# A change to a kernel

A Trainium2 kernel in raw Bass. Each change is traced through the code before it is run; then its result is given, and at the end why.

## The inputs

From the reference program:

~~~python
kernel_name = 'mk_vit_tower_cls_d1_tok_img1024_r4_246f59'
~~~

The reference program's inputs, by name, type and shape:

~~~text
x: float32 [32, 128, 128, 3]
cls_tok: float32 [1, 1, 256]
L0_tok_W: float32 [768, 256]
L0_attn_in_proj_w: float32 [768, 256]
L0_attn_in_proj_b: float32 [768]
L0_attn_out_w: float32 [256, 256]
L0_attn_out_b: float32 [256]
L0_ffn_w_gate: float32 [704, 256]
L0_ffn_w_up: float32 [704, 256]
L0_ffn_w_down: float32 [256, 704]
~~~

## The kernel

This version passes the check below.

~~~python
from contextlib import ExitStack
import concourse.bass as bass
from concourse import mybir
ALU = mybir.AluOpType
ACT = mybir.ActivationFunctionType
F32 = mybir.dt.float32
F32R = mybir.dt.float32r
U32 = mybir.dt.uint32
X = mybir.AxisListType.X
P = 128
B = 32
D = 256
T = 65
NP_TOK = T - 1
F = 768
TILES = B * NP_TOK // P
KG = 32
KIND = P // KG
BLOCKS = (512, 256)
UNROLL = 4
QUADS = 4
QW = TILES // QUADS * D
QT = TILES // QUADS
HEADS = 16
HD = D // HEADS
TOPK = 20
I = 704
IC = [(c, min(P, I - c)) for c in range(0, I, P)]
FB = 16
MIDS = (0.25, 0.75, 1.25, 1.75, 2.5, 3.5, 5.0)
HI = 0xFFFFF000
EPS = 1e-5
def build_vit(nc, xT, cls_tok, w_tok, in_wT, in_b, in_bT, out_wT, out_b, w_gate, w_up, w_down,
              feature_masks, earlier, head_mask, identity, out):
    with ExitStack() as ctx:
        def sb(name, shape, dt=F32):
            return ctx.enter_context(nc.sbuf_tensor(name, shape, dt))
        def sem(name):
            return ctx.enter_context(nc.semaphore(name))
        W8 = B * D
        NG = F // KG
        QUAD_SET = QUADS * QW
        with ExitStack() as chain_ctx:
            def chain_sb(name, shape, dt=F32):
                return chain_ctx.enter_context(nc.sbuf_tensor(name, shape, dt))
            sums = chain_sb("sums", [P, 3 * QUAD_SET])
            total, first, acc = (sums[:, n * QUAD_SET:(n + 1) * QUAD_SET].rearrange("p (q n) -> p q n", q=QUADS)
                                 for n in range(3))
            wraw, wup = (sums[:, n * NG * D:(n + 1) * NG * D].rearrange("p (g n) -> p g n", g=NG) for n in range(2))
            acc_high, acc_low, total_high, less_total_low = (
                chain_sb(name, [P, QUADS, QW], F32R) for name in ("acc_high", "acc_low", "total_high", "less_total_low"))
            raw, halves = (chain_sb(name, [P, B * NP_TOK])[:, :] for name in ("raw", "halves"))
        work = sb("work", [P, 4 * W8])
        psum = ctx.enter_context(nc.psum_tensor("psum", [P, 8, 512], F32))
        ident = sb("ident", [P, P])
        weights = sb("weights", [P, 3 * 2 * D + 2 * D + 4 * I + len(IC) * D])
        ident_r = sb("ident_r", [P, P], F32R)
        less_ident = sb("less_ident", [P, P], F32R)
        tok_split = sb("tok_split", [P, B * NP_TOK], F32R)
        wsplit = weights[:, 0:NG * D].rearrange("p (g n) -> p g n", g=NG)
        wrow = sb("wrow", [P, UNROLL, 2 * D], F32R)
        masks = sb("masks", [P, 2, KG])
        def rows(k):
            return work[0:T, k * W8:(k + 1) * W8].rearrange("p (b n) -> p b n", b=B)
        H, XN, T1, T2 = rows(0), rows(1), rows(2), rows(3)
        small = sb("small", [P, 18, B])
        sm = lambda k: small[0:T, k, :]
        lanes = sb("lanes", [P, B * 16])
        wq = weights[:, 0:1536].rearrange("p (a n) -> p a n", a=2)
        wo = weights[:, 1536:2048].rearrange("p (a n) -> p a n", a=2)
        wgu = weights[:, 2048:2048 + 4 * I].rearrange("p (w a n) -> p w a n", w=2, a=2)
        wd = weights[:, 2048 + 4 * I:].rearrange("p (c n) -> p c n", c=len(IC))
        in_bias = sb("in_bias", [P, 6])
        row_bias = sb("row_bias", [1, 2, D])
        ones = sb("ones", [P, T])
        hmask = sb("hmask", [P, 8])
        sems = {}
        def S(name):
            if name not in sems:
                sems[name] = sem(name)
            return sems[name]
        GROUPS = [n // KG for n in BLOCKS]
        PER_GROUP = KG // UNROLL
        NSTEP = UNROLL * QUADS
        LAG = 3
        BANKS = QT * D // 512
        def steps(eng, blk, slot, turn_done=lambda group: None):
            g0, n = sum(GROUPS[:blk]), GROUPS[blk]
            def one(group, ramp, final=False):
                for s in range(NSTEP):
                    slot(group, 0, s, True, lambda n: s >= n or not ramp)
                if not final:
                    turn_done(group)
                with eng.Fori(1, PER_GROUP) as turn:
                    for s in range(NSTEP):
                        slot(group, turn, s, True, lambda n: True)
            final = blk == len(GROUPS) - 1
            one(g0, True)
            with eng.Fori(1, n - final) as g:
                one(g + g0, False)
            if final:
                one(g0 + n - 1, False, True)
            for s in range(LAG):
                slot(g0 + n - 1, PER_GROUP, s, False, lambda n: s < n)
        def opens(turn, s):
            return isinstance(turn, int) and turn == 0 and s < QUADS
        def in_turns(eng, front, back):
            front(0, 0)
            with eng.Fori(0, B // 2 - 1) as pairs:
                for p in range(2):
                    front(pairs * 2 + (p + 1), 1 - p)
                    back(pairs * 2 + p, p)
            front(B - 1, 1)
            back(B - 2, 0)
            back(B - 1, 1)
        at = [0]
        def scratch(parts, *shape):
            n = 1
            for x in shape:
                n *= x
            v = work[0:parts, at[0]:at[0] + n]
            at[0] += n
            assert at[0] <= 4 * W8
            if len(shape) == 2:
                v = v.rearrange("p (a b) -> p a b", a=shape[0])
            if len(shape) == 3:
                v = v.rearrange("p (a b c) -> p a b c", a=shape[0], b=shape[1])
            return v
        def pair(parts, *shape):
            return [scratch(parts, *shape) for _ in range(2)]
        at[0] = 2 * W8
        xb, xbT = pair(T, D), pair(P, 2, T)
        shared = at[0]
        qT, kT, kM = pair(P, 2, T), pair(P, 2, T), pair(P, 2, 8, T)
        vS, cn, cT = pair(T, D), pair(T, D), pair(P, 2, T)
        sc, pT = pair(T, HEADS, T), pair(T, HEADS, T)
        mx, den, rden = pair(T, HEADS), pair(T, HEADS), pair(T, HEADS)
        at[0] = shared
        gate, hid = pair(T, I), pair(T, I)
        qa, qc = pair(T, I), pair(T, I)
        hT, bmax = pair(P, len(IC), T), pair(T, 2, I // FB)
        ffn_out = pair(T, D)
        at[0] = 2 * W8
        wld, wa, wc = (scratch(P, 1536) for _ in range(3))
        wmax = scratch(P, 2, 96)
        at[0] = 2 * W8
        earl, gt, eq = (scratch(B, T, T) for _ in range(3))
        tokE = sb("tokE", [B, 3, T])
        block = ctx.enter_context(nc.Block())
        @block.sync
        def _(sp):
            for j in range(KIND):
                sp.dma_start(wraw[KG * j:KG * (j + 1), :, :],
                             w_tok.rearrange("(g k) n -> k g n", k=KG)).then_inc(S("w_dma"), 16)
            sp.dma_start(masks[:, :, :], feature_masks).then_inc(S("const_dma"), 16)
            sp.dma_start(ident[:, :], identity).then_inc(S("const_dma"), 16)
            sp.dma_start(hmask[:, :], head_mask).then_inc(S("const_dma"), 16)
            sp.dma_start(in_bias[:, :], in_bT).then_inc(S("const_dma"), 16)
            sp.dma_start(row_bias[:, 0, :], in_b[2 * D:3 * D].rearrange("(a n) -> a n", a=1)).then_inc(S("const_dma"), 16)
            sp.dma_start(row_bias[:, 1, :], out_b.rearrange("(a n) -> a n", a=1)).then_inc(S("const_dma"), 16)
            g0 = 0
            for n in GROUPS:
                with sp.Fori(0, n) as g:
                    sp.wait_ge(S("raw_free"), g + (g0 + 1))
                    for j in range(KIND):
                        sp.dma_start(raw[KG * j:KG * (j + 1), :],
                                     xT[bass.ds((g + g0) * KG, KG), :]).then_inc(S("raw_dma"), 16)
                g0 += n
            sp.wait_ge(S("tokens_done"), 1)
            t = acc.rearrange("p q (t n) -> p (q t) n", n=D)
            for half in range(2):
                sp.dma_start(H[0:NP_TOK, half:B:2, :],
                             t[NP_TOK * half:NP_TOK * (half + 1), :, :]).then_inc(S("h_dma"), 16)
            sp.dma_start(H[NP_TOK:T, :, :], cls_tok[0].unsqueeze(1).to_broadcast([1, B, D])).then_inc(S("h_dma"), 16)
            sp.dma_start(wq[:, :, :], in_wT.rearrange("(a p) n -> p a n", p=P)).then_inc(S("h_dma"), 16)
            sp.dma_start(wo[:, :, :], out_wT.rearrange("(a p) n -> p a n", p=P)).then_inc(S("h_dma"), 16)
            for w, src in enumerate((w_gate, w_up, w_down)):
                sp.wait_ge(S("wld_free"), w + 1)
                if w < 2:
                    d3 = wld.rearrange("p (c n) -> p c n", c=len(IC))
                    sp.dma_start(d3[:, 0:5, :], src[0:5 * P, :].rearrange("(c p) n -> p c n", p=P)).then_inc(S("wld_dma"), 16)
                    sp.dma_start(d3[0:I - 5 * P, 5, :], src[5 * P:I, :]).then_inc(S("wld_dma"), 16)
                else:
                    sp.dma_start(wld[:, 0:2 * I].rearrange("p (a n) -> p a n", a=2),
                                 src.rearrange("(a p) n -> p a n", p=P)).then_inc(S("wld_dma"), 32)
            sp.wait_ge(S("lanes_free"), 1)
            sp.dma_start(earl[:, :, :], earlier).then_inc(S("earl_dma"), 16)
            sp.wait_ge(S("f_added"), B)
            o = out.rearrange("b t n -> t b n")
            sp.dma_start(o[0:1, :, :], H[NP_TOK:T, :, :]).then_inc(S("out_dma"), 16)
            sp.dma_start(o[1:T, :, :], H[0:NP_TOK, :, :]).then_inc(S("out_dma"), 16)
            sp.wait_ge(S("out_dma"), 32)
        def attention_act(act):
            with act.Fori(0, B // 2) as pairs:
                for p in range(2):
                    b = pairs * 2 + p
                    act.wait_ge(S(f"a_start{p}"), pairs + 1)
                    act.activation(xb[p], XN[:, bass.ds(b, 1), :].rearrange("p a n -> p (a n)"),
                                   ACT.Copy).then_inc(S("a_x"), 1)
                for p in range(2):
                    act.wait_ge(S("a_qkv"), pairs * 2 + (p + 1))
                    for o in range(2):
                        act.activation(qT[p][:, o, :], psum[:, 4 * p, o * T:(o + 1) * T], ACT.Identity,
                                       bias=in_bias[:, o:o + 1])
                        act.activation(kT[p][:, o, :], psum[:, 4 * p, (2 + o) * T:(3 + o) * T], ACT.Identity,
                                       bias=in_bias[:, 2 + o:3 + o])
                    act.activation(vS[p], psum[0:T, 4 * p + 1, 0:D], ACT.Copy).then_inc(S("a_kv"), 1)
                for p in range(2):
                    act.wait_ge(S("a_sub"), pairs * 2 + (p + 1))
                    act.activation(sc[p], sc[p], ACT.Exp, scale=float(HD) ** -0.5).then_inc(S("a_exp"), 1)
                for p in range(2):
                    act.wait_ge(S("a_pt"), pairs * 2 + (p + 1))
                    act.activation(pT[p].rearrange("p (g h) t -> p g (h t)", g=4), psum[0:T, 4 * p:4 * p + 4, 0:4 * T],
                                   ACT.Copy).then_inc(S("a_ptc"), 1)
        def ffn_act(act):
            def front(b, p):
                act.activation(xb[p], XN[:, bass.ds(b, 1), :].rearrange("p a n -> p (a n)"), ACT.Copy).then_inc(S("f_x"), 1)
                act.wait_ge(S("f_xt"), b + 1)
                act.activation(xbT[p].rearrange("p a t -> p (a t)"), psum[:, 4 * p, 0:2 * T], ACT.Copy).then_inc(S("f_xtc"), 1)
                act.wait_ge(S("f_gu"), b + 1)
                act.activation(gate[p].rearrange("p (a n) -> p a n", a=2), psum[0:T, 4 * p + 1:4 * p + 3, 0:I // 2],
                               ACT.Silu).then_inc(S("f_silu"), 1)
            def back(b, p):
                act.wait_ge(S("f_ht"), b + 1)
                act.activation(hT[p][:, 0:5, :], psum[:, 4 * p + 1, 0:5 * T].rearrange("p (c t) -> p c t", c=5), ACT.Copy)
                act.activation(hT[p][0:I - 5 * P, 5, :], psum[0:I - 5 * P, 4 * p + 1, 5 * T:6 * T],
                               ACT.Copy).then_inc(S("f_htc"), 1)
                act.wait_ge(S("f_o"), b + 1)
                act.activation(ffn_out[p], psum[0:T, 4 * p + 2, 0:D], ACT.Copy).then_inc(S("f_oc"), 1)
            act.wait_ge(S("ffn_rows"), 1)
            in_turns(act, front, back)
        @block.scalar
        def _(act):
            act.wait_ge(S("w_split"), 4)
            act.wait_ge(S("const_dma"), 96)
            def slot(group, turn, s, new, back_n):
                i, q = (group * PER_GROUP + turn) * NSTEP + s, s % QUADS
                if new and q == 0:
                    for part in range(2):
                        ins = act.activation(wrow[:, s // QUADS, part * D:(part + 1) * D],
                                             wsplit[:, bass.ds(group, 1), :].rearrange("p a n -> p (a n)"),
                                             ACT.Copy, scale=masks[:, part, bass.ds(turn * UNROLL + s // QUADS, 1)])
                    ins.then_inc(S("row_ready"), 1)
                if new:
                    act.wait_ge(S("acc_ready"), i + (1 + 4 * blk))
                    if opens(turn, s):
                        act.wait_ge(S("split_dve"), group + 1)
                        part = slice(q * QT * P, (q + 1) * QT * P)
                        act.activation(tok_split[:, part], halves[:, part], ACT.Copy).then_inc(S("quad_split"), 1)
                    act.activation(acc_high[:, q, :], acc[:, q, :], ACT.Copy).then_inc(S("high_ready"), 1)
                if back_n(1):
                    act.wait_ge(S("total_ready"), i)
                    p = (s - 1) % QUADS
                    act.activation(total_high[:, p, :], total[:, p, :], ACT.Copy).then_inc(S("total_high_ready"), 1)
            for blk in range(len(GROUPS)):
                steps(act, blk, slot)
            for k in range(3):
                act.wait_ge(S("sqrt_in"), k + 1)
                act.activation(sm(1), sm(0), ACT.Sqrt).then_inc(S("sqrt_out"), 1)
                if k == 1:
                    attention_act(act)
            ffn_act(act)
        @block.gpsimd
        def _(pool):
            def slot(group, turn, s, new, back_n):
                if not new:
                    return
                i, q = (group * PER_GROUP + turn) * NSTEP + s, s % QUADS
                pool.wait_ge(S("high_ready"), i + 1)
                pool.tensor_tensor(acc_low[:, q, :], acc[:, q, :], acc_high[:, q, :], ALU.subtract).then_inc(S("low_ready"), 1)
            for blk in range(len(GROUPS)):
                steps(pool, blk, slot)
        @block.tensor
        def _(pe):
            pe.wait_ge(S("ident_ready"), 2)
            def bank(s, n):
                return psum[:, (s % QUADS) * BANKS + n, :]
            def products(s, part, start, stop):
                for t in range(QT):
                    q = s % QUADS
                    last = pe.matmul(bank(s, t // 2)[:, (t % 2) * D:(t % 2 + 1) * D],
                                     tok_split[:, (q * QT + t) * P:(q * QT + t + 1) * P],
                                     wrow[:, s // QUADS % UNROLL, part * D:(part + 1) * D],
                                     start=(start and t % 2 == 0), stop=(stop and t % 2 == 1), skip_group_check=True)
                return last
            def add(s, eye, operand, start=False):
                for n in range(BANKS):
                    pe.matmul(bank(s, n), eye[:, :], operand[:, s % QUADS, n * 512:(n + 1) * 512],
                              start=start, stop=False, skip_group_check=True)
            def slot(group, turn, s, new, back_n):
                i = (group * PER_GROUP + turn) * NSTEP + s
                if new:
                    if s % QUADS == 0:
                        pe.wait_ge(S("row_ready"), (group * PER_GROUP + turn) * UNROLL + (s // QUADS + 1))
                    if opens(turn, s):
                        pe.wait_ge(S("quad_split"), group * QUADS + (s + 1))
                    pe.wait_ge(S("acc_ready"), i + (1 + 4 * blk))
                    products(s, 0, True, True).then_inc(S("products"), 1)
                if back_n(2):
                    pe.wait_ge(S("total_high_ready"), i - 1)
                    add(s - 2, ident_r, acc_high, start=True)
                    add(s - 2, less_ident, total_high)
                    products(s - 2, 0, False, False)
                    pe.wait_ge(S("total_low_ready"), i - 1)
                    add(s - 2, ident_r, less_total_low)
                    pe.wait_ge(S("low_ready"), i - 1)
                    add(s - 2, ident_r, acc_low)
                    products(s - 2, 1, False, True).then_inc(S("rest_ready"), 1)
            for blk in range(len(GROUPS)):
                steps(pe, blk, slot)
            for w in range(3):
                pe.wait_ge(S("w_quant"), w + 1)
                if w < 2:
                    v = wld.rearrange("p (c n) -> p c n", c=len(IC))
                    for a in range(2):
                        for c, (_, m) in enumerate(IC):
                            last = pe.transpose(psum[:, a * 2 + c // 4, (c % 4) * P:(c % 4) * P + m],
                                                v[0:m, c, a * P:(a + 1) * P], ident[0:m, 0:m])
                else:
                    v = wld[:, 0:2 * I].rearrange("p (a n) -> p a n", a=2)
                    for c, (o, m) in enumerate(IC):
                        for a in range(2):
                            last = pe.transpose(psum[0:m, c // 2, (c % 2) * D + a * P:(c % 2) * D + (a + 1) * P],
                                                v[:, a, o:o + m], ident[:, :])
                last.then_inc(S("w_turned"), 1)
            pe.wait_ge(S("energy"), 1)
            pe.transpose(psum[0:B, 0, 0:T], sm(4), ident[0:T, 0:T]).then_inc(S("energy_t"), 1)
            pe.wait_ge(S("picked"), 1)
            pe.transpose(psum[0:T, 1, 0:B], tokE[:, 2, :], ident[0:B, 0:B]).then_inc(S("picked_t"), 1)
            for r in range(2):
                pe.wait_ge(S("banks_read"), r + 1)
                for n in range(8):
                    last = pe.matmul(psum[0:T, n, :], ones[0:T, :],
                                     XN.rearrange("p b n -> p (b n)")[:, (8 * r + n) * 512:(8 * r + n + 1) * 512],
                                     start=True, stop=True)
                last.then_inc(S("mean_sum"), 1)
            with pe.Fori(0, B // 2) as pairs:
                for p in range(2):
                    pe.wait_ge(S("a_x"), pairs * 2 + (p + 1))
                    for a in range(2):
                        last = pe.transpose(psum[:, 4 * p + 3, a * T:(a + 1) * T], xb[p][:, a * P:(a + 1) * P], ident[0:T, 0:T])
                    last.then_inc(S("a_xt"), 1)
                for p in range(2):
                    pe.wait_ge(S("a_xtc"), pairs * 2 + (p + 1))
                    for o in range(4):
                        for a in range(2):
                            pe.matmul(psum[:, 4 * p, o * T:(o + 1) * T], wq[:, a, o * P:(o + 1) * P], xbT[p][:, a, :],
                                      start=(a == 0), stop=(a == 1))
                    v = psum[0:T, 4 * p + 1, 0:D]
                    for a in range(2):
                        pe.matmul(v, xbT[p][:, a, :], wq[:, a, 2 * D:3 * D], start=(a == 0), stop=False)
                    pe.matmul(v, ones[0:1, :], row_bias[:, 0, :], start=False, stop=True).then_inc(S("a_qkv"), 1)
                for p in range(2):
                    pe.wait_ge(S("a_km"), pairs * 2 + (p + 1))
                    for g in range(4):
                        last = pe.matmul(psum[0:T, 4 * p + g, 0:4 * T], qT[p][:, g // 2, :],
                                         kM[p][:, g // 2, (g % 2) * 4:(g % 2) * 4 + 4, :].rearrange("p h t -> p (h t)"),
                                         start=True, stop=True)
                    last.then_inc(S("a_sc"), 1)
                for p in range(2):
                    pe.wait_ge(S("a_exp"), pairs * 2 + (p + 1))
                    for h in range(HEADS):
                        last = pe.transpose(psum[0:T, 4 * p + h // 4, (h % 4) * T:(h % 4 + 1) * T], sc[p][:, h, :],
                                            ident[0:T, 0:T])
                    last.then_inc(S("a_pt"), 1)
                for p in range(2):
                    pe.wait_ge(S("a_ptc"), pairs * 2 + (p + 1))
                    for h in range(HEADS):
                        last = pe.matmul(psum[0:T, 4 * p, h * HD:(h + 1) * HD], pT[p][:, h, :], vS[p][:, h * HD:(h + 1) * HD],
                                         start=True, stop=True)
                    last.then_inc(S("a_pv"), 1)
                for p in range(2):
                    pe.wait_ge(S("a_cn"), pairs * 2 + (p + 1))
                    for a in range(2):
                        last = pe.transpose(psum[:, 4 * p + 1, a * T:(a + 1) * T], cn[p][:, a * P:(a + 1) * P], ident[0:T, 0:T])
                    last.then_inc(S("a_ct"), 1)
                for p in range(2):
                    pe.wait_ge(S("a_ctc"), pairs * 2 + (p + 1))
                    o = psum[0:T, 4 * p + 2, 0:D]
                    for a in range(2):
                        pe.matmul(o, cT[p][:, a, :], wo[:, a, :], start=(a == 0), stop=False)
                    pe.matmul(o, ones[0:1, :], row_bias[:, 1, :], start=False, stop=True).then_inc(S("a_o"), 1)
            def front(b, p):
                pe.wait_ge(S("f_x"), b + 1)
                for a in range(2):
                    last = pe.transpose(psum[:, 4 * p, a * T:(a + 1) * T], xb[p][:, a * P:(a + 1) * P], ident[0:T, 0:T])
                last.then_inc(S("f_xt"), 1)
                pe.wait_ge(S("f_xtc"), b + 1)
                pe.wait_ge(S("f_oc"), b + 1)
                for w, n in ((0, 0), (0, 1), (1, 0), (1, 1)):
                    for a in range(2):
                        last = pe.matmul(psum[0:T, 4 * p + (1 + 2 * w + n) % 4, 0:I // 2], xbT[p][:, a, :],
                                         wgu[:, w, a, n * (I // 2):(n + 1) * (I // 2)], start=(a == 0), stop=(a == 1))
                last.then_inc(S("f_gu"), 1)
            def back(b, p):
                pe.wait_ge(S("f_q"), b + 1)
                for c, (o, m) in enumerate(IC):
                    last = pe.transpose(psum[0:m, 4 * p + 1, c * T:(c + 1) * T], hid[p][:, o:o + m], ident[0:T, 0:T])
                last.then_inc(S("f_ht"), 1)
                pe.wait_ge(S("f_htc"), b + 1)
                for c, (_, m) in enumerate(IC):
                    last = pe.matmul(psum[0:T, 4 * p + 2, 0:D], hT[p][0:m, c, :], wd[0:m, c, :],
                                     start=(c == 0), stop=(c == len(IC) - 1))
                last.then_inc(S("f_o"), 1)
            in_turns(pe, front, back)
        @block.vector
        def _(dve):
            count = [0]
            def link(ins):
                count[0] += 1
                ins.then_inc(S("vec"), 1)
                dve.wait_ge(S("vec"), count[0])
            dve.sem_inc(S("raw_free"), 1)
            dve.wait_ge(S("const_dma"), 96)
            dve.tensor_copy(ident_r[:, :], ident[:, :]).then_inc(S("ident_ready"), 1)
            dve.tensor_scalar(less_ident[:, :], ident[:, :], -1.0, None, ALU.mult).then_inc(S("ident_ready"), 1)
            dve.wait_ge(S("w_dma"), 64)
            link(dve.tensor_scalar(wup.bitcast(U32), wraw.bitcast(U32), HI, None, ALU.bitwise_and))
            for j in range(KIND):
                r = slice(KG * j, KG * (j + 1))
                if j % 2 == 0:
                    dve.tensor_copy(wsplit[r], wup[r]).then_inc(S("w_split"), 1)
                else:
                    dve.tensor_tensor(wsplit[r], wraw[r], wup[r], ALU.subtract).then_inc(S("w_split"), 1)
            dve.wait_ge(S("w_split"), 4)
            def rest(s):
                b = s % QUADS * BANKS
                return psum[:, b:b + BANKS, :]
            def banks(v, s):
                return v[:, s % QUADS, :].rearrange("p (k n) -> p k n", n=512)
            def slot(group, turn, s, new, back_n):
                i = (group * PER_GROUP + turn) * NSTEP + s
                q = s % QUADS
                if back_n(3):
                    dve.wait_ge(S("rest_ready"), i - 2)
                    dve.tensor_tensor(banks(acc, s - 3), rest(s - 3), banks(total, s - 3),
                                      ALU.add).then_inc(S("acc_ready"), 1)
                if new:
                    dve.wait_ge(S("products"), i + 1)
                    dve.wait_ge(S("acc_ready"), i + (1 + 4 * blk))
                    dve.tensor_tensor(banks(total, s), rest(s), banks(acc, s), ALU.add).then_inc(S("total_ready"), 1)
                if back_n(1):
                    dve.wait_ge(S("total_high_ready"), i)
                    p = (s - 1) % QUADS
                    dve.tensor_tensor(less_total_low[:, p, :], total_high[:, p, :], total[:, p, :],
                                      ALU.subtract).then_inc(S("total_low_ready"), 1)
            def split(group):
                dve.wait_ge(S("raw_dma"), (group + 1) * 64)
                dve.tensor_scalar(halves.bitcast(U32), raw.bitcast(U32), HI, None,
                                  ALU.bitwise_and).then_inc(S("split_hi"), 1)
                dve.wait_ge(S("split_hi"), group + 1)
                dve.tensor_tensor(halves[2 * KG:P, :], raw[2 * KG:P, :], halves[2 * KG:P, :],
                                  ALU.subtract).then_inc(S("split_dve"), 1)
                dve.wait_ge(S("split_dve"), group + 1)
                dve.sem_inc(S("raw_free"), 1)
            def split_next(group):
                dve.wait_ge(S("quad_split"), (group + 1) * QUADS)
                split(group + 1)
            split(0)
            for blk in range(len(GROUPS)):
                dve.memset(acc, 0.0).then_inc(S("acc_ready"), 4)
                steps(dve, blk, slot, split_next)
                done = sum(GROUPS[:blk + 1]) * PER_GROUP * NSTEP + 4 * (blk + 1)
                dve.wait_ge(S("acc_ready"), done)
                if blk == 0:
                    link(dve.tensor_copy(first, acc))
                else:
                    dve.tensor_tensor(acc, first, acc, ALU.add).then_inc(S("tokens_done"), 1)
            def fp4(x, a, c, top, scale):
                n = x.free_size() // FB
                blocks = lambda v: v.rearrange("p (b s) -> p b s", s=FB)
                wide = lambda v: v.unsqueeze(2).to_broadcast([v.shape[0], n, FB])
                def above(k):
                    return dve.scalar_tensor_tensor(out=c, in0=a, scalar=MIDS[k], in1=c, op0=ALU.is_gt, op1=ALU.add)
                link(dve.tensor_reduce(top, blocks(x), X, ALU.max, apply_absolute_value=True))
                link(dve.tensor_scalar(top, top, 1.0 / 6.0, 1e-12, ALU.mult, ALU.max))
                link(dve.reciprocal(scale, top))
                link(dve.tensor_scalar(a.bitcast(U32), x.bitcast(U32), 0x7FFFFFFF, None, ALU.bitwise_and))
                link(dve.tensor_tensor(blocks(a), blocks(a), wide(scale), ALU.mult))
                dve.tensor_scalar(top, top, 0.5, None, ALU.mult)
                link(dve.tensor_scalar(c, a, MIDS[6], 2.0, ALU.is_gt, ALU.mult))
                link(above(5))
                link(above(4))
                link(dve.tensor_scalar(c, c, 2.0, None, ALU.mult))
                for k in range(4):
                    link(above(k))
                link(dve.tensor_tensor(blocks(c), blocks(c), wide(top), ALU.mult))
                return dve.scalar_tensor_tensor(out=x.bitcast(U32), in0=x.bitcast(U32), scalar=0x80000000,
                                                in1=c.bitcast(U32), op0=ALU.bitwise_and, op1=ALU.bitwise_or)
            dve.wait_ge(S("tokens_done"), 1)
            dve.wait_ge(S("h_dma"), 80)
            dve.memset(ones[:, :], 1.0)
            link(dve.memset(wld, 0.0))
            dve.sem_inc(S("wld_free"), 1)
            for w in range(3):
                dve.wait_ge(S("wld_dma"), 32 * (w + 1))
                n = 6 * D if w < 2 else 2 * I
                fp4(wld[:, 0:n], wa[:, 0:n], wc[:, 0:n],
                    wmax[:, 0, 0:n // FB], wmax[:, 1, 0:n // FB]).then_inc(S("w_quant"), 1)
                dve.wait_ge(S("w_turned"), w + 1)
                if w < 2:
                    for a in range(2):
                        dve.tensor_copy(wgu[:, w, a, 0:512], psum[:, a * 2, :])
                        last = dve.tensor_copy(wgu[:, w, a, 512:I], psum[:, a * 2 + 1, 0:I - 512])
                else:
                    for c, (_, m) in enumerate(IC):
                        last = dve.tensor_copy(wd[0:m, c, :], psum[0:m, c // 2, (c % 2) * D:(c % 2 + 1) * D])
                link(last)
                dve.sem_inc(S("wld_free"), 1)
            def wide(v, n=D):
                return v.unsqueeze(2).to_broadcast([T, v.shape[1], n])
            def root(k, n):
                y, yh, yl, r, t = sm(1), sm(13), sm(14), sm(15), sm(16)
                dve.sem_inc(S("sqrt_in"), 1)
                dve.wait_ge(S("sqrt_out"), n)
                link(dve.tensor_scalar(yh.bitcast(U32), y.bitcast(U32), HI, None, ALU.bitwise_and))
                link(dve.tensor_tensor(yl, y, yh, ALU.subtract))
                link(dve.tensor_tensor(t, yh, yh, ALU.mult))
                link(dve.tensor_tensor(r, sm(0), t, ALU.subtract))
                link(dve.scalar_tensor_tensor(out=t, in0=yh, scalar=2.0, in1=yl, op0=ALU.mult, op1=ALU.mult))
                link(dve.tensor_tensor(r, r, t, ALU.subtract))
                link(dve.tensor_tensor(t, yl, yl, ALU.mult))
                link(dve.tensor_tensor(r, r, t, ALU.subtract))
                link(dve.tensor_scalar(t, y, 2.0, 1e-30, ALU.mult, ALU.max))
                link(dve.reciprocal(t, t))
                link(dve.tensor_tensor(r, r, t, ALU.mult))
                link(dve.tensor_tensor(sm(k), y, r, ALU.add))
            def mean_lanes(src, k):
                ln = lanes[0:T, :].rearrange("p (b l) -> p b l", l=16)
                link(dve.tensor_reduce(ln, src.rearrange("p b (i l) -> p b l i", l=16), X, ALU.add))
                link(dve.tensor_tensor(ln[:, :, 0:4], ln[:, :, 0:4], ln[:, :, 4:8], ALU.add))
                link(dve.tensor_tensor(ln[:, :, 8:12], ln[:, :, 8:12], ln[:, :, 12:16], ALU.add))
                link(dve.tensor_tensor(ln[:, :, 0:4], ln[:, :, 0:4], ln[:, :, 8:12], ALU.add))
                link(dve.tensor_tensor(ln[:, :, 0:4:2], ln[:, :, 0:4:2], ln[:, :, 1:4:2], ALU.add))
                link(dve.tensor_tensor(ln[:, :, 0:1], ln[:, :, 0:1], ln[:, :, 2:3], ALU.add))
                link(dve.tensor_scalar(sm(k), ln[:, :, 0], 1.0 / D, None, ALU.mult))
            def squares(src, k):
                link(dve.tensor_tensor(T1, src, src, ALU.mult))
                w8 = lanes[0:T, 0:8 * B].rearrange("p (b w) -> p b w", w=8)
                link(dve.tensor_reduce(w8, T1.rearrange("p b (w s) -> p b w s", s=32), X, ALU.add))
                link(dve.tensor_reduce(sm(k), w8, X, ALU.add))
            def deviation(n):
                mean_lanes(H, 2)
                link(dve.tensor_tensor(XN, H, wide(sm(2)), ALU.subtract))
                squares(XN, 3)
                link(dve.tensor_scalar(sm(0), sm(3), 1.0 / D, EPS, ALU.mult, ALU.add))
                root(5, n)
            deviation(1)
            sh, sl, rs = sm(6), sm(7), sm(8)
            link(dve.tensor_scalar(sh.bitcast(U32), sm(5).bitcast(U32), HI, None, ALU.bitwise_and))
            link(dve.tensor_tensor(sl, sm(5), sh, ALU.subtract))
            link(dve.reciprocal(rs, sm(5)))
            for c in range(4):
                i = slice(8 * c, 8 * c + 8)
                d = XN[:, i, :]
                q0, qh, ql, pr = T1[:, 0:8, :], T1[:, 8:16, :], T1[:, 16:24, :], T1[:, 24:32, :]
                wsh, wsl, wrs = (wide(v[:, i]) for v in (sh, sl, rs))
                rem = T2[:, 0:8, :]
                link(dve.tensor_tensor(q0, d, wrs, ALU.mult))
                link(dve.tensor_scalar(qh.bitcast(U32), q0.bitcast(U32), HI, None, ALU.bitwise_and))
                link(dve.tensor_tensor(ql, q0, qh, ALU.subtract))
                link(dve.tensor_tensor(pr, qh, wsh, ALU.mult))
                link(dve.tensor_tensor(rem, d, pr, ALU.subtract))
                for qx, sx in ((qh, wsl), (ql, wsh), (ql, wsl)):
                    link(dve.tensor_tensor(pr, qx, sx, ALU.mult))
                    link(dve.tensor_tensor(rem, rem, pr, ALU.subtract))
                link(dve.tensor_tensor(rem, rem, wrs, ALU.mult))
                link(dve.tensor_tensor(d, q0, rem, ALU.add))
            squares(XN, 0)
            root(4, 2)
            dve.sem_inc(S("energy"), 1)
            dve.sem_inc(S("lanes_free"), 1)
            dve.wait_ge(S("energy_t"), 1)
            link(dve.tensor_copy(tokE[:, 0, :], psum[0:B, 0, 0:T]))
            ej = tokE[:, 0, :].unsqueeze(1).to_broadcast([B, T, T])
            ei = tokE[:, 0, :].unsqueeze(2).to_broadcast([B, T, T])
            dve.wait_ge(S("earl_dma"), 16)
            dve.tensor_tensor(gt, ej, ei, ALU.is_gt)
            link(dve.tensor_tensor(eq, ej, ei, ALU.is_equal))
            link(dve.tensor_tensor(eq, eq, earl, ALU.mult))
            link(dve.tensor_tensor(gt, gt, eq, ALU.add))
            link(dve.tensor_reduce(tokE[:, 1, :], gt, X, ALU.add))
            dve.tensor_scalar(tokE[:, 2, :], tokE[:, 1, :], float(TOPK), None, ALU.is_lt).then_inc(S("picked"), 1)
            dve.wait_ge(S("picked_t"), 1)
            link(dve.tensor_copy(sm(9), psum[0:T, 1, 0:B]))
            dve.sem_inc(S("banks_read"), 1)
            link(dve.tensor_scalar(sm(10), sm(9), -1.0 / T, 1.0 / T, ALU.mult, ALU.add))
            for r in range(2):
                dve.wait_ge(S("mean_sum"), r + 1)
                i = slice(16 * r, 16 * r + 16)
                ps = psum[0:T, :, :].rearrange("p k (b n) -> p (k b) n", n=D)
                ins = dve.tensor_tensor(T1[:, i, :], ps, wide(sm(10)[:, i]), ALU.mult)
                link(ins)
                dve.sem_inc(S("banks_read"), 1)
            link(dve.tensor_tensor(H, H, T1, ALU.add))
            for p in range(2):
                dve.sem_inc(S(f"a_start{p}"), 1)
            with dve.Fori(0, B // 2) as pairs:
                for p in range(2):
                    dve.wait_ge(S("a_xt"), pairs * 2 + (p + 1))
                    dve.tensor_copy(xbT[p].rearrange("p a t -> p (a t)"), psum[:, 4 * p + 3, 0:2 * T]).then_inc(S("a_xtc"), 1)
                for p in range(2):
                    dve.wait_ge(S("a_kv"), pairs * 2 + (p + 1))
                    for o in range(2):
                        ins = dve.tensor_tensor(kM[p][:, o, :, :], kT[p][:, o, :].unsqueeze(1).to_broadcast([P, 8, T]),
                                                hmask[:, :].unsqueeze(2).to_broadcast([P, 8, T]), ALU.mult)
                    ins.then_inc(S("a_km"), 1)
                for p in range(2):
                    s4 = psum[0:T, 4 * p:4 * p + 4, 0:4 * T].rearrange("p g (h t) -> p g h t", t=T)
                    dve.wait_ge(S("a_sc"), pairs * 2 + (p + 1))
                    dve.tensor_reduce(mx[p].rearrange("p (g h) -> p g h", g=4), s4, X, ALU.max).then_inc(S("a_mx"), 1)
                    dve.wait_ge(S("a_mx"), pairs * 2 + (p + 1))
                    for g in range(4):
                        ins = dve.tensor_tensor(sc[p][:, 4 * g:4 * g + 4, :], s4[:, g, :, :],
                                                mx[p][:, 4 * g:4 * g + 4].unsqueeze(2).to_broadcast([T, 4, T]), ALU.subtract)
                    ins.then_inc(S("a_sub"), 1)
                for p in range(2):
                    dve.wait_ge(S("a_exp"), pairs * 2 + (p + 1))
                    dve.tensor_reduce(den[p], sc[p], X, ALU.add).then_inc(S("a_den"), 1)
                for p in range(2):
                    dve.wait_ge(S("a_den"), pairs * 2 + (p + 1))
                    dve.reciprocal(rden[p], den[p]).then_inc(S("a_rden"), 1)
                for p in range(2):
                    heads = lambda v: v.rearrange("p (h e) -> p h e", e=HD)
                    dve.wait_ge(S("a_pv"), pairs * 2 + (p + 1))
                    dve.wait_ge(S("a_rden"), pairs * 2 + (p + 1))
                    dve.tensor_tensor(heads(cn[p]), heads(psum[0:T, 4 * p, 0:D]),
                                      rden[p].unsqueeze(2).to_broadcast([T, HEADS, HD]), ALU.mult).then_inc(S("a_cn"), 1)
                for p in range(2):
                    dve.wait_ge(S("a_ct"), pairs * 2 + (p + 1))
                    dve.tensor_copy(cT[p].rearrange("p a t -> p (a t)"), psum[:, 4 * p + 1, 0:2 * T]).then_inc(S("a_ctc"), 1)
                for p in range(2):
                    b = pairs * 2 + p
                    dve.wait_ge(S("a_o"), pairs * 2 + (p + 1))
                    hb = H[:, bass.ds(b, 1), :].rearrange("p a n -> p (a n)")
                    dve.scalar_tensor_tensor(out=hb, in0=psum[0:T, 4 * p + 2, 0:D], scalar=small[0:T, 9, bass.ds(b, 1)],
                                             in1=hb, op0=ALU.mult, op1=ALU.add).then_inc(S(f"a_start{p}"), 1)
            for p in range(2):
                dve.wait_ge(S(f"a_start{p}"), B // 2 + 1)
            deviation(3)
            link(dve.reciprocal(sm(8), sm(5)))
            link(dve.tensor_tensor(XN, XN, wide(sm(8)), ALU.mult))
            xf = XN.rearrange("p b n -> p (b n)")
            t1, t2 = T1.rearrange("p b n -> p (b n)"), T2.rearrange("p b n -> p (b n)")
            for c in range(4):
                n = W8 // 4
                link(fp4(xf[:, c * n:(c + 1) * n], t1[:, 0:n], t1[:, n:2 * n],
                         t2[:, 0:n // FB], t2[:, n // FB:2 * n // FB]))
            dve.sem_inc(S("f_oc"), 2)
            dve.sem_inc(S("ffn_rows"), 1)
            N_LINKS = 15
            def front(b, p):
                nonlocal link
                per = [0]
                def link(ins):
                    per[0] += 1
                    ins.then_inc(S("vec_image"), 1)
                    dve.wait_ge(S("vec_image"), b * N_LINKS + per[0])
                dve.wait_ge(S("f_silu"), b + 1)
                for n in range(2):
                    part = slice(n * (I // 2), (n + 1) * (I // 2))
                    ins = dve.tensor_tensor(hid[p][:, part], psum[0:T, 4 * p + (3 + n) % 4, 0:I // 2], gate[p][:, part], ALU.mult)
                link(ins)
                fp4(hid[p], qa[p], qc[p], bmax[p][:, 0, :], bmax[p][:, 1, :]).then_inc(S("f_q"), 1)
                assert per[0] == N_LINKS, per[0]
            def back(b, p):
                hb = H[:, bass.ds(b, 1), :].rearrange("p a n -> p (a n)")
                dve.wait_ge(S("f_oc"), b + 3)
                dve.tensor_tensor(hb, ffn_out[p], hb, ALU.add).then_inc(S("f_added"), 1)
            in_turns(dve, front, back)
    return nc
def kernel(x, cls_tok, L0_tok_W, L0_attn_in_proj_w, L0_attn_in_proj_b, L0_attn_out_w, L0_attn_out_b,
           L0_ffn_w_gate, L0_ffn_w_up, L0_ffn_w_down):
    import numpy as np
    import concourse.bacc as bacc
    from concourse.bass_utils import run_bass_kernel_spmd as run
    s = 16
    x = np.asarray(x)
    xT = x.reshape(B, 8, s, 8, s, 3).transpose(2, 4, 5, 0, 1, 3).reshape(F, B * NP_TOK)
    p = np.arange(P)
    kind0 = (p[:, None] < KG) & (p[:, None] % KG == np.arange(KG)[None])
    kinds = (p[:, None] >= KG) & (p[:, None] % KG == np.arange(KG)[None])
    masks = np.stack([kind0, kinds], 1).astype(np.float32)
    place = np.concatenate([np.arange(1, T), [0]])
    earlier = np.broadcast_to((place[None, :] < place[:, None]), (B, T, T)).astype(np.float32)
    head = (p[:, None] // HD == np.arange(8)[None]).astype(np.float32)
    arrays = {
        "xT": xT, "cls_tok": cls_tok, "w_tok": L0_tok_W, "in_wT": np.asarray(L0_attn_in_proj_w).T,
        "in_b": L0_attn_in_proj_b, "in_bT": np.asarray(L0_attn_in_proj_b).reshape(6, P).T, "out_wT": np.asarray(L0_attn_out_w).T, "out_b": L0_attn_out_b,
        "w_gate": L0_ffn_w_gate, "w_up": L0_ffn_w_up, "w_down": L0_ffn_w_down,
        "feature_masks": masks, "earlier": earlier, "head_mask": head, "identity": np.eye(P, dtype=np.float32),
    }
    arrays = {n + "_in": np.ascontiguousarray(a) for n, a in arrays.items()}
    nc = bacc.Bacc("TRN2", target_bir_lowering=False, num_devices=1)
    args = [nc.dram_tensor(n, a.shape, mybir.dt.from_np(a.dtype), kind="ExternalInput").ap() for n, a in arrays.items()]
    o = nc.dram_tensor("out_0", (B, T, D), F32, kind="ExternalOutput").ap()
    build_vit(nc, *args, o)
    return run(nc, [arrays], core_ids=[0]).results[0]["out_0"]
~~~

## The check

Each version is built for the chip and then run in the instruction-level simulator with its race detector on. The run must end, and the outputs must be finite and agree with the reference within bounds. A version can fail by a data race, a semaphore race, a deadlock, NaN or inf, wrong values, a read of memory that it has not written, or a refusal by the build. The simulator fills memory that was never written with NaN and refuses most reads of bytes that still belong to an earlier tile.

## Change 1, to the kernel above

~~~diff
--- before.py
+++ after.py
@@ -44,11 +44,10 @@
             def chain_sb(name, shape, dt=F32):
                 return chain_ctx.enter_context(nc.sbuf_tensor(name, shape, dt))
             sums = chain_sb("sums", [P, 3 * QUAD_SET])
-            total, first, acc = (sums[:, n * QUAD_SET:(n + 1) * QUAD_SET].rearrange("p (q n) -> p q n", q=QUADS)
-                                 for n in range(3))
+            first, acc = (sums[:, n * QUAD_SET:(n + 1) * QUAD_SET].rearrange("p (q n) -> p q n", q=QUADS) for n in (1, 2))
             wraw, wup = (sums[:, n * NG * D:(n + 1) * NG * D].rearrange("p (g n) -> p g n", g=NG) for n in range(2))
-            acc_high, acc_low, total_high, less_total_low = (
-                chain_sb(name, [P, QUADS, QW], F32R) for name in ("acc_high", "acc_low", "total_high", "less_total_low"))
+            acc_high, acc_low, total_high = (
+                chain_sb(name, [P, QUADS, QW], F32R) for name in ("acc_high", "acc_low", "total_high"))
             raw, halves = (chain_sb(name, [P, B * NP_TOK])[:, :] for name in ("raw", "halves"))
         work = sb("work", [P, 4 * W8])
         psum = ctx.enter_context(nc.psum_tensor("psum", [P, 8, 512], F32))
@@ -82,7 +81,7 @@
         GROUPS = [n // KG for n in BLOCKS]
         PER_GROUP = KG // UNROLL
         NSTEP = UNROLL * QUADS
-        LAG = 3
+        LAG = 2
         BANKS = QT * D // 512
         def steps(eng, blk, slot, turn_done=lambda group: None):
             g0, n = sum(GROUPS[:blk]), GROUPS[blk]
@@ -248,10 +247,6 @@
                         part = slice(q * QT * P, (q + 1) * QT * P)
                         act.activation(tok_split[:, part], halves[:, part], ACT.Copy).then_inc(S("quad_split"), 1)
                     act.activation(acc_high[:, q, :], acc[:, q, :], ACT.Copy).then_inc(S("high_ready"), 1)
-                if back_n(1):
-                    act.wait_ge(S("total_ready"), i)
-                    p = (s - 1) % QUADS
-                    act.activation(total_high[:, p, :], total[:, p, :], ACT.Copy).then_inc(S("total_high_ready"), 1)
             for blk in range(len(GROUPS)):
                 steps(act, blk, slot)
             for k in range(3):
@@ -296,16 +291,14 @@
                         pe.wait_ge(S("quad_split"), group * QUADS + (s + 1))
                     pe.wait_ge(S("acc_ready"), i + (1 + 4 * blk))
                     products(s, 0, True, True).then_inc(S("products"), 1)
-                if back_n(2):
-                    pe.wait_ge(S("total_high_ready"), i - 1)
-                    add(s - 2, ident_r, acc_high, start=True)
-                    add(s - 2, less_ident, total_high)
-                    products(s - 2, 0, False, False)
-                    pe.wait_ge(S("total_low_ready"), i - 1)
-                    add(s - 2, ident_r, less_total_low)
-                    pe.wait_ge(S("low_ready"), i - 1)
-                    add(s - 2, ident_r, acc_low)
-                    products(s - 2, 1, False, True).then_inc(S("rest_ready"), 1)
+                if back_n(1):
+                    pe.wait_ge(S("total_high_ready"), i)
+                    add(s - 1, ident_r, acc_high, start=True)
+                    add(s - 1, less_ident, total_high)
+                    products(s - 1, 0, False, False)
+                    pe.wait_ge(S("low_ready"), i)
+                    add(s - 1, ident_r, acc_low)
+                    products(s - 1, 1, False, True).then_inc(S("rest_ready"), 1)
             for blk in range(len(GROUPS)):
                 steps(pe, blk, slot)
             for w in range(3):
@@ -431,19 +424,14 @@
             def slot(group, turn, s, new, back_n):
                 i = (group * PER_GROUP + turn) * NSTEP + s
                 q = s % QUADS
-                if back_n(3):
-                    dve.wait_ge(S("rest_ready"), i - 2)
-                    dve.tensor_tensor(banks(acc, s - 3), rest(s - 3), banks(total, s - 3),
+                if back_n(2):
+                    dve.wait_ge(S("rest_ready"), i - 1)
+                    dve.tensor_tensor(banks(acc, s - 2), rest(s - 2), banks(total_high, s - 2),
                                       ALU.add).then_inc(S("acc_ready"), 1)
                 if new:
                     dve.wait_ge(S("products"), i + 1)
                     dve.wait_ge(S("acc_ready"), i + (1 + 4 * blk))
-                    dve.tensor_tensor(banks(total, s), rest(s), banks(acc, s), ALU.add).then_inc(S("total_ready"), 1)
-                if back_n(1):
-                    dve.wait_ge(S("total_high_ready"), i)
-                    p = (s - 1) % QUADS
-                    dve.tensor_tensor(less_total_low[:, p, :], total_high[:, p, :], total[:, p, :],
-                                      ALU.subtract).then_inc(S("total_low_ready"), 1)
+                    dve.tensor_tensor(banks(total_high, s), rest(s), banks(acc, s), ALU.add).then_inc(S("total_high_ready"), 1)
             def split(group):
                 dve.wait_ge(S("raw_dma"), (group + 1) * 64)
                 dve.tensor_scalar(halves.bitcast(U32), raw.bitcast(U32), HI, None,
~~~

### Trace

1. The diff, hunk by hunk.
 - Buffers: `total` and `less_total_low` disappear. `first, acc` keep their offsets in `sums`, and `total_high` (F32R, [128, 4, 1024]) stays.
 - `LAG` goes from 3 to 2.
 - Scalar: the block with `act.wait_ge(S("total_ready"), i)` and the copy into `total_high` is removed.
 - Tensor: the rest moves from s-2 to s-1. It now waits on `total_high_ready >= i` and then `low_ready >= i`; the `total_low_ready` wait and the `less_total_low` add are gone.
 - Vector: the acc update moves from s-3 to s-2 and reads `total_high`. The total is written straight into `total_high` with `total_high_ready`, and the subtraction is removed.

2. Space and overlay. The chain held 49152 + 4·16384 + 2·8192 = 131072 bytes per partition, exactly `work`. It is now 114688, and `work` still starts at the same base, so space does not grow. `acc` sits at bytes 32768 to 49152, still outside H (0 to 32768), so the H load reads and writes different bytes. `wraw` and `wup` span `sums` 0 to 12288 elements as before, and the vector queue waits `w_split >= 4` before the acc memset.

3. Operands. `tensor_tensor(banks(total_high, s), rest(s), banks(acc, s), ALU.add)` has one PSUM input and one SBUF input, writing F32R. The kernel already writes F32R from this engine (`wsplit`), and it already reads `total_high` there. Legal.

4. Arithmetic. Is the lost low part of the total missed? The rest is now acc_high - total_high + products + acc_low, the exact error of the rounded total. `acc = rest + total_high` restores it. With `total_high` on both sides, `less_total_low` has nothing left to correct, so the values hold if every operand is current.

5. Counts. QT = 4 and BANKS = 2, so quad q owns banks 2q and 2q+1. At global index i, step i-1 has raised `total_high_ready` to i, so the tensor wait is exact. `low_ready >= i` likewise covers step i-1. The vector wait `rest_ready >= i - 1` covers step i-2. In the drain, s=0 runs the last rest and the acc update of the step before it, and s=1 runs the last acc update. LAG = 2 suffices, with no hang.

6. Bank reuse. `products(s, 0, True, True)` overwrites the bank of step s-4. `acc_ready >= i + (1 + 4 * blk)` is met by memset's 4 plus the acc update of step i-4, so that read is finished. The rest's `start=True` overwrites products(s-1) only after `total_high_ready >= i`, which the vector read of that bank raises. Closed.

7. `total_high` reuse. Its writer at s follows `acc_ready` for step s-4. That update followed `rest_ready`, so the tensor reads have ended; matmuls complete in program order, as the Trainium skill's PSUM page says. The vector read two slots later waits `rest_ready`, and the tensor engine had waited on `total_high_ready` first. Closed both ways.

8. What did the removed scalar block carry? Before, `total_high_ready` was raised by the scalar engine after `act.activation(acc_high[:, q, :], ...)` of the same step on the same FIFO queue, so the tensor wait on it also covered `acc_high`. Now the vector engine raises it. The tensor code is:
 `pe.wait_ge(S("total_high_ready"), i)`
 `add(s - 1, ident_r, acc_high, start=True)`
 ...
 `pe.wait_ge(S("low_ready"), i)`.
 `low_ready` does imply `high_ready`, but it is waited on after `acc_high` has been read. Does another wait order the read?

9. First trips, group 0, turn 0.
 - s=1: rest(0) reads `acc_high` of step 0. The slot opens with `quad_split >= 2`, raised by the scalar engine after its step 0 `acc_high`; FIFO order covers it.
 - s=2 and s=3: `quad_split >= 3` and `>= 4` cover steps 1 and 2.
 - s=4: `row_ready >= 2` is raised by wrow copies queued after `acc_high` of step 3. Covered.
 - s=5: rest(4) reads `acc_high[:, 0, :]` of step 4. `opens` is false and 5 % 4 is not 0. The waits are `acc_ready >= 6`, which covers step 1, and `total_high_ready >= 5`.

10. What does `total_high_ready >= 5` imply? The vector total of step 4 waited `products >= 5` and `acc_ready >= 5` (step 0's acc). Products(4) waited `row_ready >= 2` and the same `acc_ready`. The scalar `acc_high` copy of step 4 also starts from `acc_ready >= 5`, after the wrow copies, and raises only `high_ready`. Only gpsimd waits on that, and its `low_ready` reaches the tensor queue after the read. The scalar write and the tensor read therefore run on separate branches with no edge between them.

11. Middle trip, turn 3, s=6: rest(5) reads `acc_high[:, 1, :]`. The last `row_ready` was at s=4 and covers step 3. `acc_ready` at i covers step i-4 = 2. Nothing covers step 5, so the gap recurs for s%4 = 2, 3 and 1 in every later turn. The drain at s=0 reads step 15 with no `row_ready` wait either, since `new` is False.

12. Remaining reuse hazards. The `acc_high` and `acc_low` overwrites at s follow `acc_ready` of step s-4, hence that step's rest. An acc update at s-2 follows `rest_ready`, hence `low_ready` and `high_ready`, so the scalar and gpsimd reads of acc are done. At `opens`, tok_split's previous readers are covered by `acc_ready` of step i-4. `wrow` row 0 is rewritten after the previous turn's step 11 is done, past its last reader at step 3. These all close.

13. Ranking. The missing edge from the scalar `acc_high` write to the tensor read is first met at slot 5 of the first turn, and it is structural. Late timing would feed stale `acc_high` and give wrong sums, but the detector meets the unordered pair first. No build refusal or hang was found. The forecast is a data race on `acc_high`.

Verdict before the run: it fails with a data race (chance of passing: 4 in 100).

### Result

The version failed with a data race.

~~~text
RaceCondition: Single-core race (core 0)
READ(acc_high) without proper synchronization with prior op WRITE(acc_high) which is Activation instruction #13, but this READ is only synchronized with Activation instructions through #12.
Prior Instruction I-149 : ACT Activation wait:S[acc_ready]>=5 out=[dt.float32r@acc_high_set:[[4096, 128], [1, 1024]]] in=[dt.float32@sums_set+8192:[[12288, 128], [1, 1024]], 0, 1, 0] func=ActivationFunctionType.Copy  update:S[high_ready]++1
Current Instruction I-1985 :  PE Matmult wait:S[total_high_ready]>=5 out=[dt.float32@psum_set:[[4096, 128], [1, 512]]] in=[dt.float32r@acc_high_set:[[4096, 128], [1, 512]], dt.float32r@ident_r_set:[[128, 128], [1, 128]]] start_tensor_calc=True stop_tensor_calc=False tile_size=(128, 128) tile_position=(0, 0) 
  Fi
~~~

## Trying a fix

Steps 8 to 10 found this. Activation #13 is step 4's `acc_high` copy, which raises `high_ready`; #12 is the second wrow copy behind `row_ready >= 2`. A tensor wait on `high_ready >= i` supplies the edge, also in later turns and the drain, while `low_ready` stays late.

~~~diff
--- before.py
+++ after.py
@@ -294,4 +294,5 @@
                 if back_n(1):
                     pe.wait_ge(S("total_high_ready"), i)
+                    pe.wait_ge(S("high_ready"), i)
                     add(s - 1, ident_r, acc_high, start=True)
                     add(s - 1, less_ident, total_high)
~~~

Step i-1's scalar copy raises `high_ready` to i, so the wait orders it before the tensor read at every slot. Only the scalar queue increments that semaphore, in order, and the copy needs only the acc update of step i-5, so no cycle arises. Reuse of acc_high, total_high, wrow and the banks still closes. The remaining risk is accuracy, since the larger rest now carries the rounding of the total. Chance of passing: 90 in 100.

The patched version passed the check.

The run confirms that the added wait closes the reported pair and hides no second failure; accuracy held too. The patched version was not run on a chip. It cures the fault and keeps all of change 1. Moving the `low_ready` wait up would also do, but would hold three groups of matmuls behind gpsimd. "needs only the acc update of step i-5" is false where a quad opens: the queue also waits on `split_dve` there.

## Why change 1 failed

The deciding rule comes from the Trainium skill's overview: engines synchronize only through semaphores. A wait on a compute instruction's increment covers the compute that precedes the increment on the in-order queue that raises it, and what that queue had itself waited for. Before change 1 that was the scalar queue, where the copy into `total_high` followed the `acc_high` copy of the same step. A chip could read stale `acc_high`, so it is at risk too; not run there.

The trace in hindsight. The forecast was right; steps 8 to 10 decided it. Step 3 is false in "already writes F32R from this engine (`wsplit`)": `wsplit` is a slice of `weights`, which is F32. The vector engine's F32R writes in the kernel before change 1 are `ident_r`, `less_ident` and `less_total_low`, so the operand remains supported. Step 11 is false in "in every later turn": turn 0 of each later group waits `quad_split` for s below 4, which covers slots 1 to 3 there. Slots 5 to 7, 9 to 11 and 13 to 15 remain open there. The patched version leaves no gap at these places, nor in the drain, since the new wait stands in the same `back_n(1)` branch.

To carry over. When the engine that raises a semaphore changes, list every earlier access that the wait also covered, on the old engine's in-order queue or through that engine's own waits. Then check that each conflicting access that relied on the wait is still ordered after it by some other path, and add a wait where none is left.
